# A change to a kernel

A Trainium2 kernel in raw Bass. Each change is traced through the code before it is run; then its result is given, and at the end why.

## The inputs

From the reference program:

~~~python
kernel_name = 'mk_xattn_ffn_d2_seqx_r4_e7d21c'
~~~

The reference program's inputs, by name, type and shape:

~~~text
x: float32 [4, 1024, 256]
ctx_1024: float32 [4, 154, 256]
mask_Bx1x1xS2_ik0: int32 [4, 1, 1, 154]
L0_xattn_W: float32 [256, 512]
L0_xattn_b: float32 [256]
L0_ffn_Wg: float32 [8, 256]
L0_ffn_W1: float32 [8, 512, 256]
L0_ffn_W2: float32 [8, 256, 512]
L0_ffn_W3: float32 [8, 512, 256]
L1_xattn_W_out: float32 [256, 256]
L1_ffn_w_gate: float32 [768, 256]
L1_ffn_w_up: float32 [768, 256]
L1_ffn_w_down: float32 [256, 768]
~~~

## The kernel

This version passes the check below. Parts that the changes do not touch are left out, as marked.

~~~python
from contextlib import ExitStack
import numpy as np
# ... lines 3 to 8 stand in the diff
I16 = mybir.dt.int16
U16 = mybir.dt.uint16
ALU = mybir.AluOpType
ACT = mybir.ActivationFunctionType
AX = mybir.AxisListType
P = 128
B, L, D = 4, 1024, 256
N = B * L
NT = N // P
BT = L // P
DC = D // P
S2 = 154
SR = S2 - P
E, CAP, H = 8, 512, 512
HC = H // P
CT = CAP // P
SEG = P // E
ROW = D + E
HEADS, HD = 16, 16
HI = 768
HIC = HI // P
QB = 32
EPS = 1e-5
STEP = 4
NS = NT // STEP
C_ID, C_BLK, C_TRI = 0, P, 2 * P
# ... lines 35 to 40 left out
C_ONE = C_TILE + 2 * P
# ... lines 42 to 62 left out
class Chain:
    def __init__(self, eng, sem):
        self.eng, self.sem, self.n = eng, sem, 0
    def step(self, ins):
        ins.then_inc(self.sem, 1)
        self.n += 1
    def wait(self):
        self.eng.wait_ge(self.sem, self.n)
    def link(self, ins):
        self.step(ins)
        self.wait()
# ... lines 74 to 101 left out
def build(nc, a, out, dump=None):
    with ExitStack() as ctx:
        def sem(name):
            return ctx.enter_context(nc.semaphore(name))
        def sb(stack, name, shape, dt=F32):
            return stack.enter_context(nc.sbuf_tensor(name, shape, dt))
# ... lines 108 to 113 left out
        def global_max(dve, ch, n, turned, at):
            ch.link(dve.tensor_reduce(amax[:], am[:, 0:n], AX.X, ALU.max))
            dve.wait_ge(turned, at + 1)
            ch.link(dve.tensor_reduce(am1[:], bank[3][0:1, 0:P], AX.X, ALU.max))
        def spread_max(pe, chain, turned, first):
            pe.wait_ge(chain, first)
            pe.transpose(bank[3][0:1, 0:P], amax[:], ident).then_inc(turned, 1)
            pe.wait_ge(chain, first + 1)
            pe.matmul(bank[3][:, 512:513], ones[0:1, :], am1[:], start=True, stop=True).then_inc(turned, 1)
        cst = sb(ctx, "cst", [P, C_END])
        ident = cst[:, C_ID:C_ID + P]
        ones = cst[:, C_ONE:C_ONE + P]
        x1 = sb(ctx, "x1", [P, NT, D])
        stats = sb(ctx, "stats", [P, NT, 6])
        mean = sb(ctx, "mean", [P, NT])
        rstd = sb(ctx, "rstd", [P, NT])
# ... lines 130 to 141 left out
        xr = sb(resid, "xr", [P, NT, D])
# ... lines 143 to 147 left out
        scores = sb(l0, "scores", [P, NT, E])
        with ExitStack() as st:
            wx2T = sb(st, "wx2T", [P, DC, D])
            b_bc = sb(st, "b_bc", [P, D])
            ctx_lo = sb(st, "ctx_lo", [P, B, D])
            ctx_hi = sb(st, "ctx_hi", [SR, B, D])
# ... lines 154 to 162 left out
                def _(sp):
                    sp.dma_start(cst[:], a["cst"]).then_inc(cst_in, 16)
                    for b in range(B):
                        sp.dma_start(xr[:, b * BT:(b + 1) * BT, :],
                                     tiles(a["x"])[:, b * BT:(b + 1) * BT, :]).then_inc(x_in[b], 16)
# ... lines 168 to 219 left out
                def _(pool):
                    for b in range(B):
                        pool.wait_ge(x_in[b], 16)
                        pool.wait_ge(bias_bc, b + 1)
                        t = slice(b * BT, (b + 1) * BT)
                        pool.tensor_tensor(x1[:, t, :], xr[:, t, :],
                                           bias[:, b:b + 1, :].broadcast_to([P, BT, D]), ALU.add).then_inc(x1_pre, 1)
        b_xn, b_t, b_xnT, b_mm, b_x1, b_st = (sem(n) for n in ("b_xn", "b_t", "b_xnT", "b_mm", "b_x1", "b_st"))
        b_dve, b_root, b_var = sem("b_dve"), sem("b_root"), sem("b_var")
        with nc.Block() as block:
# ... lines 230 to 252 left out
            def _(pe):
                pe.sem_inc(b_t, 2)
                def turned(s, i):
                    pe.wait_ge(b_xn, s * STEP + STEP)
                    pe.wait_ge(b_xnT, s + 1)
                    for k in range(STEP):
                        for c in range(DC):
                            mm = pe.transpose(bank[i][:, (k * DC + c) * P:(k * DC + c + 1) * P],
                                              xn[i][:, k, c * P:(c + 1) * P], ident)
                    mm.then_inc(b_t, 1)
# ... lines 263 to 285 left out
        with nc.Block() as block:
# ... lines 287 to 315 left out
            def _(pe):
                pe.sem_inc(c_t, 2)
                def turned(s, i):
                    pe.wait_ge(c_xn, s * STEP + STEP)
                    pe.wait_ge(c_xnT, s + 1)
                    for k in range(STEP):
                        for c in range(DC):
                            mm = pe.transpose(bank[i][:, (k * DC + c) * P:(k * DC + c + 1) * P],
                                              xn[i][:, k, c * P:(c + 1) * P], ident)
                    mm.then_inc(c_t, 1)
# ... lines 326 to 335 left out
            def _(act):
                act.sem_inc(c_xnT, 2)
                def copied(s, i):
                    act.wait_ge(c_t, s + 3)
                    act.copy(xnT[i][:].rearrange("p k c t -> p (k c t)"), bank[i][:, :]).then_inc(c_xnT, 1)
                act.preload_act_table(ACT.Exp)
                paired(act, NS, copied)
# ... lines 343 to 455 left out
                def _(act):
                    act.wait_ge(d_dve, 12)
                    act.activation(v[:], sg[:], ACT.Exp, bias=negmax).then_inc(d_act, 1)
# ... lines 459 to 493 left out
        with ExitStack() as st:
# ... lines 495 to 509 left out
            with nc.Block() as block:
                @block.sync
                def _(sp):
                    def weights(e, i):
                        sp.wait_ge(e_y, e + 1)
                        sp.dma_start(w1[i][:], a["w1T"][bass.ds(e, 1)].rearrange("o (c p) h -> p (o c) h", p=P)).then_inc(e_w[i], 16)
                        sp.dma_start(w3[i][:], a["w3T"][bass.ds(e, 1)].rearrange("o (c p) h -> p (o c) h", p=P)).then_inc(e_w[i], 16)
                        sp.dma_start(w2[i][:], a["w2T"][bass.ds(e, 1)].rearrange("o (c p) d -> p (o c) d", p=P)).then_inc(e_w[i], 16)
                    paired(sp, E, weights)
# ... lines 519 to 559 left out
                def _(act):
                    act.sem_inc(e_xc, 1)
                    def copied(e, i):
                        act.wait_ge(e_xT, e + 3)
                        act.copy(xgT[i][:].rearrange("p c t -> p (c t)"), bank[0][:, :]).then_inc(e_xc, 1)
# ... lines 565 to 573 left out
                def _(pe):
                    pe.sem_inc(e_xT, 2)
                    pe.sem_inc(e_y, 2)
                    def turned(e, i):
# ... lines 578 to 602 left out
        with ExitStack() as st:
# ... lines 604 to 608 left out
            f_in = [sem(f"f_in{b}") for b in range(B)]
            f_w, f_dve, f_st, f_root, f_var, f_wq, f_wt = (sem(n) for n in ("f_w", "f_dve", "f_st", "f_root", "f_var", "f_wq", "f_wt"))
            wblk = wn[:].rearrange("p (n q) -> p n q", q=QB)
            with nc.Block() as block:
                @block.sync
                def _(sp):
                    for b in range(B):
                        t = slice(b * BT, (b + 1) * BT)
                        sp.dma_start(xr[:, t, :], tiles(x2_dram)[:, t, :]).then_inc(f_in[b], 16)
                @block.scalar
                def _(act):
                    at = 0
# ... lines 621 to 628 left out
                def _(dve):
                    ch = Chain(dve, f_dve)
                    dve.wait_ge(f_w, 48)
                    ch.link(dve.tensor_reduce(wmax[:], wblk, AX.X, ALU.max, apply_absolute_value=True))
                    ch.link(dve.tensor_scalar(wmax[:], wmax[:], 1.0 / 7, 1e-12, ALU.mult, ALU.max))
                    ch.link(dve.reciprocal(winv[:], wmax[:]))
                    ch.link(dve.tensor_tensor(wi[:].rearrange("p (n q) -> p n q", q=QB), wblk,
                                              winv[:].unsqueeze(2).broadcast_to([P, NW // QB, QB]), ALU.mult))
                    dve.tensor_tensor(wblk, wi[:].rearrange("p (n q) -> p n q", q=QB),
                                      wmax[:].unsqueeze(2).broadcast_to([P, NW // QB, QB]), ALU.mult).then_inc(f_wq, 1)
                    for b in range(B):
                        dve.wait_ge(f_in[b], 16)
                        with dve.Fori(b * BT, (b + 1) * BT, 1) as t:
                            dve.bn_stats(stats[:, t, :], xr[:, t, :]).then_inc(f_st, 1)
                    dve.wait_ge(f_st, NT)
                    norm_variance(dve, ch, stats, mean[:], var[:], tmp[:])
                    dve.engine_nop().then_inc(f_var, 1)
                    dve.wait_ge(f_root, 1)
                    norm_rstd(dve, ch, root[:], var[:], rstd[:], tmp[:])
                    for i, wT in enumerate((wupT, wgateT)):
# ... lines 649 to 653 left out
                        dve.tensor_copy(wdownT[:, g * 3:g * 3 + 3, :], bank[g][:, 0:3 * D].rearrange("p (c d) -> p c d", c=3)).then_inc(f_dve, 1)
                @block.tensor
                def _(pe):
                    pe.wait_ge(f_wq, 1)
                    for i in range(2):
                        for c in range(DC):
                            for n in range(HIC):
                                w = wn[:, i * HIC * D + n * D + c * P:i * HIC * D + n * D + (c + 1) * P]
                                mm = pe.transpose(bank[i * DC + c][:, n * P:(n + 1) * P], w, ident)
                            mm.then_inc(f_wt, 1)
                    pe.wait_ge(f_dve, 18)
                    for g in range(2):
                        for c in range(3):
                            for n in range(DC):
                                at = 2 * HIC * D + n * HI + (g * 3 + c) * P
                                mm = pe.transpose(bank[g][:, c * D + n * P:c * D + (n + 1) * P], wn[:, at:at + P], ident)
                        mm.then_inc(f_wt, 1)
        if dump == 2:
            return finish(nc, out, xr, sem)
# ... lines 673 to 681 stand in the diff
            mk_lo, mk_rr, mk_hi = sb(st, "mk_lo", [P, B], I32), sb(st, "mk_rr", [RR, B], I32), sb(st, "mk_hi", [SR, B], I32)
            va_lo, va_rr, va_hi = sb(st, "va_lo", [P, B]), sb(st, "va_rr", [RR, B]), sb(st, "va_hi", [SR, B])
# ... lines 684 to 717 stand in the diff
                    sp.dma_start(ctx_lo[:], a["ctx"][:, 0:P, :].rearrange("b s d -> s b d")).then_inc(g_in, 16)
                    sp.dma_start(ctx_hi[:], a["ctx"][:, P:S2, :].rearrange("b s d -> s b d")).then_inc(g_in, 16)
                    sp.dma_start(woT[:], a["woT"].rearrange("(c p) e -> p c e", p=P)).then_inc(g_in, 16)
                    sp.dma_start(tailones[:], a["tail"]).then_inc(g_in, 16)
                    sp.dma_start(mk_lo[:], a["maskT"][0:P, :]).then_inc(g_mk, 16)
# ... lines 723 to 763 stand in the diff
                        ch.link(dve.tensor_tensor(bi[:], va[:], anyv[0:n, :], ALU.subtract))
# ... lines 765 to 962 stand in the diff
        MAGIC = 1.5 * 2.0 ** 23
        xqT = x1[:].rearrange("p t d -> p (t d)").rearrange("p (c t) -> p c t", c=DC)
        with ExitStack() as st:
            xn = [sb(st, f"hxn{i}", [P, STEP, D]) for i in range(2)]
            h_x3, h_dve, h_st, h_var, h_root, h_xn, h_am, h_pe, h_xq, h_t, h_xqT = (
                sem("h_" + n) for n in "x3 dve st var root xn am pe xq t xqT".split())
            with nc.Block() as block:
                @block.sync
                def _(sp):
                    for b in range(B):
                        t = slice(b * BT, (b + 1) * BT)
                        sp.dma_start(tiles(x3_dram)[:, t, :], xr[:, t, :]).then_inc(h_x3, 16)
                    sp.wait_ge(h_x3, 16 * B)
                @block.vector
                def _(dve):
                    ch = Chain(dve, h_dve)
                    with dve.Fori(0, NT, 1) as t:
                        dve.bn_stats(stats[:, t, :], xr[:, t, :]).then_inc(h_st, 1)
                    dve.wait_ge(h_st, NT)
                    norm_variance(dve, ch, stats, mean[:], var[:], tmp[:])
                    dve.engine_nop().then_inc(h_var, 1)
                    dve.wait_ge(h_root, 1)
                    norm_rstd(dve, ch, root[:], var[:], rstd[:], tmp[:])
                    def normed(s, i):
                        for k in range(STEP):
                            t = s * STEP + k
                            dve.tensor_scalar(xn[i][:, k, :], xr[:, t, :], mean[:, bass.ds(t, 1)], rstd[:, bass.ds(t, 1)],
                                              ALU.subtract, ALU.mult).then_inc(h_xn, 1)
                    def largest(s, i):
# ... lines 992 to 994 left out
                        dve.tensor_reduce(am[:, bass.ds(s, 1)], xn[i][:], AX.XY, ALU.max,
                                          apply_absolute_value=True).then_inc(h_am, 1)
                    dve.sem_inc(h_am, 2)
# ... lines 998 to 1002 left out
                    ch.link(dve.reciprocal(qs[:, 1:2], qs[:, 0:1]))
                    def quantized(s, i):
# ... lines 1005 to 1007 left out
                        dve.tensor_scalar(xn[i][:], xn[i][:], qs[:, 1:2], MAGIC, ALU.mult, ALU.add).then_inc(h_xq, 1)
                    paired(dve, NS, quantized)
                @block.scalar
                def _(act):
# ... lines 1012 to 1014 left out
                    act.sem_inc(h_xqT, 2)
# ... lines 1016 to 1021 left out
                def _(pe):
                    spread_max(pe, h_dve, h_pe, 13)
                    pe.sem_inc(h_t, 2)
                    def turned(s, i):
# ... lines 1026 to 1041 left out
        for stage, wT in (("up", wupT), ("gate", wgateT)):
            i_mm, i_f, i_am, i_dve, i_pe, i_q = (sem(f"{stage}_" + n) for n in "mm f am dve pe q".split())
            with nc.Block() as block:
                @block.tensor
                def _(pe):
                    pe.sem_inc(i_f, PAIRS)
# ... lines 1048 to 1057 left out
                def _(act):
                    with act.Fori(0, NB_, 1) as s:
                        for j in range(PAIRS):
                            act.wait_ge(i_mm, s * PAIRS + j + 1)
                            act.copy(fb[:, j * 2:j * 2 + 2, bass.ds(s * TB_, TB_)],
                                     bank[j][:].rearrange("p (m t) -> p m t", m=2)).then_inc(i_f, 1)
                @block.vector
                def _(dve):
                    ch = Chain(dve, i_dve)
                    with dve.Fori(0, NB_, 1) as s:
                        for j in range(PAIRS):
                            dve.wait_ge(i_f, s * PAIRS + j + 1 + PAIRS)
                            dve.tensor_reduce(am[:, bass.ds(s * PAIRS + j, 1)], fb[:, j * 2:j * 2 + 2, bass.ds(s * TB_, TB_)],
                                              AX.XY, ALU.max, apply_absolute_value=True).then_inc(i_am, 1)
# ... lines 1072 to 1074 left out
                    at = 2 if stage == "up" else 4
# ... lines 1076 to 1136 left out
                def _(act):
                    act.preload_act_table(ACT.Sigmoid)
                    def sigmoid(n, i):
                        act.wait_ge(k_gq, n + 1)
                        act.wait_ge(k_g, n + 1)
                        act.activation(sg[i], gq[i], ACT.Sigmoid, scale=qs[:, 4:5]).then_inc(k_sg, 1)
                    paired(act, NC, sigmoid)
                @block.tensor
                def _(pe):
                    spread_max(pe, k_dve, k_pe, 1)
                    spread_max(pe, k_dve, k_pe, 1 + 1 + 5 + 1)
        upst.close()
        with ExitStack() as st:
            oi = [sb(st, f"oi{i}", [P, HIC, TB_], I16) for i in range(2)]
            oq = [x1[:].rearrange("p t d -> p (t d)")[:, i * 3072:(i + 1) * 3072].rearrange("p (c t) -> p c t", c=HIC) for i in range(2)]
            x3 = [sb(st, f"x3_{i}", [P, STEP, D]) for i in range(2)]
# ... lines 1153 to 1184 left out
                def _(act):
                    act.sem_inc(m_q, 2)
                    def widened(s, i):
                        act.wait_ge(m_i, s + 1)
                        act.wait_ge(m_mm, s + 1)
                        act.copy(oq[i], oi[i][:]).then_inc(m_q, 1)
                    paired(act, NB_, widened)
# ... lines 1192 to 1208 left out
        def _(sp):
            sp.dma_start(out.rearrange("(t p) d -> p t d", p=P), buf[:]).then_inc(o, 16)
            sp.wait_ge(o, 16)
    return nc
def kernel(x, ctx_1024, mask_Bx1x1xS2_ik0, L0_xattn_W, L0_xattn_b, L0_ffn_Wg, L0_ffn_W1, L0_ffn_W2, L0_ffn_W3,
# ... lines 1214 to 1216 left out
    def turned(w):
        return np.ascontiguousarray(np.swapaxes(np.asarray(w), -1, -2))
# ... lines 1219 to 1238 left out
~~~

## The check

Each version is built for the chip and then run in the instruction-level simulator with its race detector on. The run must end, and the outputs must be finite and agree with the reference within bounds. A version can fail by a data race, a semaphore race, a deadlock, NaN or inf, wrong values, a read of memory that it has not written, or a refusal by the build. The simulator fills memory that was never written with NaN and refuses most reads of bytes that still belong to an earlier tile. The race detector takes semaphore waits and drains, with what follows from them, as order. Queue order serves between TensorE's matmuls and transposes, except in the row-tile case below; on another engine it does not order a compute instruction's write after an earlier compute instruction's read, whatever the distance. It also counts as data races, when nothing orders them, two engines on one PSUM bank and 32-partition quadrant, reads included; two matmuls from different row tiles of one tiling mode into one bank and quadrant; and two Pool instructions in which different Q7 cores both read or both write the same 16 partitions, the cores being counted from each operand's start partition. A wait on an engine's compute instruction covers its earlier compute instructions. Most reads of SBUF or PSUM bytes last written under another tensor's name are refused, padding included.

## Change 1, to the kernel above

~~~diff
--- before.py
+++ after.py
@@ -3,6 +3,7 @@
 import concourse.bass as bass
 from concourse import mybir
 F32 = mybir.dt.float32
+F32R = mybir.dt.float32r
 BF16 = mybir.dt.bfloat16
 I32 = mybir.dt.int32
 U32 = mybir.dt.uint32
@@ -673,9 +674,13 @@
         with ExitStack() as st:
             QT = 4
             QN = QT * P
+            NQ = N // QN
             G, GH = 4, 4
-            HW = 32
             RR = GH * SR
+            SW = 64
+            PR = HEADS // 2
+            MROW = 3 * HD
+            MW = 32
             woT = sb(st, "woT", [P, DC, D])
             ctx_lo = sb(st, "actx_lo", [P, B, D])
             ctx_hi = sb(st, "actx_hi", [SR, B, D])
@@ -684,34 +689,36 @@
             sc_lo, sc_rr = sb(st, "sc_lo", [P, B]), sb(st, "sc_rr", [RR, B])
             bi_lo, bi_rr, bi_hi = sb(st, "bi_lo", [P, B]), sb(st, "bi_rr", [RR, B]), sb(st, "bi_hi", [SR, B])
             anyv = sb(st, "anyv", [P, B])
-            kx_lo = sb(st, "kx_lo", [P, HEADS, HW])
-            kx_hi = sb(st, "kx_hi", [SR, HEADS, HW])
-            K = [sb(st, f"K{i}", [P, G, GH, P]) for i in range(2)]
-            Kr = [sb(st, f"Kr{i}", [P, G, GH, SR]) for i in range(2)]
+            kx = [sb(st, f"kx{n}", [n, HEADS, SW], F32R) for n in (P, SR)]
+            kxb = [sb(st, f"kxb{n}", [n, HEADS, MW], BF16) for n in (P, SR)]
+            K = [sb(st, f"K{i}", [P, PR, 2, P], F32R) for i in range(2)]
+            Kr = [sb(st, f"Kr{i}", [P, PR, RR], F32R) for i in range(2)]
             Kb = [sb(st, f"Kb{i}", [P, G, GH, S2], BF16) for i in range(2)]
-            V = [sb(st, f"V{i}", [P, HEADS, HW]) for i in range(2)]
-            Vr = [sb(st, f"Vr{i}", [RR, G, GH, HW]) for i in range(2)]
-            q = sb(st, "q", [P, QT, HEADS, HW])
-            qb = sb(st, "qb", [P, QT, HEADS, HW], BF16)
+            V = [sb(st, f"V{i}", [P, PR, 2, 2 * HD]) for i in range(2)]
+            Vr = [sb(st, f"Vr{i}", [RR, G, GH, HD]) for i in range(2)]
+            mcol = [sb(st, f"mcol{i}", [P, 4]) for i in range(2)]
+            ones2 = sb(st, "ones2", [P, 2, 2 * HD])
+            tailones = sb(st, "tailones", [RR, GH * HD])
+            q = sb(st, "q", [P, QT, HEADS, HD])
+            qb = sb(st, "qb", [P, QT, HEADS, MW], BF16)
+            qx = sb(st, "qx", [P, QT, HEADS, SW], F32R)
             qTb = sb(st, "qTb", [P, QT, G, P], BF16)
-            qT = sb(st, "qT", [P, G, QT, P])
+            qT = sb(st, "qT", [P, PR, QT, P], F32R)
             pr = [sb(st, f"pr{i}", [P, QN]) for i in range(2)]
-            o_sb = sb(st, "o_sb", [P, G, QN])
-            mcol = [sb(st, f"mcol{i}", [P, 4]) for i in range(2)]
-            rec = sb(st, "rec", [P, HEADS])
-            att = [sb(st, f"att{i}", [P, D]) for i in range(2)]
-            attT = [sb(st, f"attT{i}", [P, DC, P]) for i in range(2)]
-            tailones = sb(st, "tailones", [RR, GH * HD])
+            rec = sb(st, "rec", [P, QN])
+            attT = [sb(st, f"attT{i}", [P, QN]) for i in range(2)]
             identb = sb(st, "identb", [P, P], BF16)
-            g_in, g_dve, g_mk, g_any, g_pool = (sem(n) for n in ("g_in", "g_dve", "g_mk", "g_any", "g_pool"))
-            g_mc = sem("g_mc")
+            identr = sb(st, "identr", [P, P], F32R)
+            g_in, g_dve, g_mk, g_any, g_pool, g_set = (sem(n) for n in ("g_in", "g_dve", "g_mk", "g_any", "g_pool", "g_set"))
+            (g_q, g_qb, g_qx, g_tb, g_qTb, g_mx, g_red, g_tf, g_qTa, g_qTd, g_s, g_p, g_pv, g_n, g_pj, g_x3, g_kx, g_kt,
+             g_K, g_mc, g_done, g_go) = (sem("g_" + n) for n in (
+                "q qb qx tb qTb mx red tf qTa qTd s p pv n pj x3 kx kt K mc done go".split()))
             g_vr = [sem(f"g_vr{i}") for i in range(2)]
-            (g_kx, g_kt, g_K, g_v, g_q, g_qb, g_qTb, g_tb, g_mx, g_red, g_tf, g_qT, g_s, g_p, g_pv, g_o, g_ot, g_att,
-             g_at, g_attT, g_pj, g_x3, g_done) = (sem("g_" + n + "_n") for n in (
-                "kx kt K v q qb qTb tb mx red tf qT s p pv o ot att at attT pj x3 done".split()))
             TB, MX, SP_, OO = bank
             half = 512
             units = G * (GH + 1)
+            NKX, NKE = 12, 16
+            MAX_AT = 4
             with nc.Block() as block:
                 @block.sync
                 def _(sp):
@@ -723,41 +730,19 @@
                     sp.dma_start(mk_hi[:], a["maskT"][P:S2, :]).then_inc(g_mk, 16)
                     for h in range(GH):
                         sp.dma_start(mk_rr[h * SR:(h + 1) * SR, :], a["maskT"][P:S2, :]).then_inc(g_mk, 16)
-                    sp.wait_ge(g_pool, 14)
-                    with sp.Fori(0, B // 2, 1) as i:
-                        for b in range(2):
-                            sp.wait_ge(g_done, i * 2 + (b + 1))
-                            for h in range(GH):
-                                sp.dma_start(Vr[b][h * SR:(h + 1) * SR, :, h, 0:HD],
-                                             a["ctx"][bass.ds(i * 2 + b, 1), P:S2, :].rearrange("o s (g h d) -> (o s) g h d", g=G, h=GH)[:, :, h, :]
-                                             ).then_inc(g_vr[b], 16)
+                    sp.wait_ge(g_in, 64)
                 @block.gpsimd
                 def _(pool):
-                    def put(ins):
-                        ins.then_inc(g_pool, 1)
-                    for i in range(2):
-                        put(pool.memset(K[i][:], 0.0))
-                        put(pool.memset(Kr[i][:], 0.0))
-                        put(pool.memset(Kb[i][:], 0.0))
-                        put(pool.memset(V[i][:], 1.0))
-                        put(pool.memset(Vr[i][:], 0.0))
-                        put(pool.memset(kx_lo[:] if i == 0 else kx_hi[:], 0.0))
-                        put(pool.memset(q[:], 0.0) if i == 0 else pool.memset(qb[:], 0.0))
+                    for t in (*K, *Kr, *Kb, *V, *Vr, *kx, *kxb, qx, qb, ones2):
+                        pool.memset(t[:].bitcast(F32) if t.dtype == F32R else t[:], 0.0).then_inc(g_pool, 1)
                 @block.vector
                 def _(dve):
                     ch = Chain(dve, g_dve)
-                    dve.wait_ge(g_pool, 14)
-                    ch.step(dve.memset(kx_lo[:, :, HD:HD + 1], 1.0))
-                    ch.step(dve.memset(kx_hi[:, :, HD:HD + 1], 1.0))
-                    ch.step(dve.memset(qb[:, :, :, HD + 1:HD + 2], 1.0))
-                    ch.step(dve.tensor_copy(identb[:], ident))
-                    dve.wait_ge(g_in, 64)
-                    for i in range(2):
-                        ch.step(dve.tensor_copy(Vr[i][:, :, :, HD:HW],
-                                                tailones[:].unsqueeze(1).broadcast_to([RR, G, GH * HD]).rearrange("r g (h d) -> r g h d", h=GH)))
                     dve.wait_ge(g_mk, 16 * 6)
                     for m, va in ((mk_lo, va_lo), (mk_hi, va_hi), (mk_rr, va_rr)):
                         ch.step(dve.tensor_scalar(va[:], m[:], 0.0, None, ALU.not_equal))
+                    ch.step(dve.tensor_copy(identb[:], ident))
+                    ch.step(dve.tensor_copy(identr[:], ident))
                     dve.wait_ge(g_any, 1)
                     ch.link(dve.tensor_scalar(anyv[:], TB[:, 0:B], 0.0, None, ALU.is_gt))
                     for va, bi, n in ((va_lo, bi_lo, P), (va_hi, bi_hi, SR), (va_rr, bi_rr, RR)):
@@ -765,198 +750,284 @@
                         ch.link(dve.tensor_scalar(bi[:], bi[:], 1e20, None, ALU.mult))
                     for va, s_ in ((va_lo, sc_lo), (va_rr, sc_rr)):
                         ch.link(dve.tensor_scalar(s_[:], va[:], 1.0 / 16, None, ALU.mult))
-                    dve.sem_inc(g_done, 2)
-                    def keys(b, i):
-                        dve.tensor_copy(kx_lo[:, :, 0:HD], ctx_lo[:, bass.ds(b, 1), :].rearrange("p o (h d) -> p (o h) d", d=HD)).then_inc(g_kx, 1)
-                        dve.tensor_copy(kx_hi[:, :, 0:HD], ctx_hi[:, bass.ds(b, 1), :].rearrange("p o (h d) -> p (o h) d", d=HD)).then_inc(g_kx, 1)
-                        dve.tensor_copy(kx_lo[:, :, HD + 1:HD + 2], bi_lo[:, bass.ds(b, 1)].unsqueeze(1).broadcast_to([P, HEADS, 1])).then_inc(g_kx, 1)
-                        dve.tensor_copy(kx_hi[:, :, HD + 1:HD + 2], bi_hi[:, bass.ds(b, 1)].unsqueeze(1).broadcast_to([SR, HEADS, 1])).then_inc(g_kx, 1)
-                        dve.tensor_copy(V[i][:, :, 0:HD], ctx_lo[:, bass.ds(b, 1), :].rearrange("p o (h d) -> p (o h) d", d=HD)).then_inc(g_v, 1)
+                    dve.wait_ge(g_pool, 17)
+                    for t in kx:
+                        ch.step(dve.tensor_copy(t[:, :, MROW:MROW + 1], ones[0:t.shape[0], 0:HEADS].unsqueeze(2)))
+                    ch.step(dve.memset(qb[:, :, :, HD:HD + 1], 1.0))
+                    for h in range(2):
+                        ch.step(dve.memset(ones2[:, h, h * HD:(h + 1) * HD], 1.0))
+                    ch.wait()
+                @block.tensor
+                def _(pe):
+                    pe.wait_ge(g_dve, 3)
+                    pe.matmul(TB[:, 0:B], ones, va_lo[:], start=True, stop=False)
+                    pe.matmul(TB[:, 0:B], ones[0:SR, :], va_hi[:], start=False, stop=True).then_inc(g_any, 1)
+            def blocks(eng, first, key_prep, body):
+                first()
+                with eng.Fori(0, B // 2, 1) as i:
+                    for b in range(2):
+                        bb = i * 2 + b
+                        for r in range(2):
+                            s = bb * 2 + r
+                            body(s, b, r, s + 1 if (b, r) != (1, 1) else i * -4 + 4)
+                            if r == 0:
+                                key_prep(bb + 1, 1 - b, bb + 1 if b == 0 else i * -2 + 2)
+            with nc.Block() as block:
+                @block.sync
+                def _(sp):
+                    def tails(b, i, at):
+                        sp.wait_ge(g_done, b + 1)
+                        for h in range(GH):
+                            sp.dma_start(Vr[i][h * SR:(h + 1) * SR, :, h, :],
+                                         a["ctx"][bass.ds(at, 1), P:S2, :].rearrange("o s (g h d) -> (o s) g h d", g=G, h=GH)[:, :, h, :]
+                                         ).then_inc(g_vr[i], 16)
+                    blocks(sp, lambda: tails(0, 0, 0), tails, lambda s, b, r, nx: None)
+                    sp.wait_ge(g_vr[0], 16 * GH * 3)
+                    sp.wait_ge(g_vr[1], 16 * GH * 2)
+                @block.gpsimd
+                def _(pool):
+                    def keys(b, i, at):
+                        pool.wait_ge(g_kt, b + 1)
+                        pool.wait_ge(g_done, b + 1)
+                        pool.sem_inc(g_go, 1)
+                        for n, (c, bi) in enumerate(((ctx_lo, bi_lo), (ctx_hi, bi_hi))):
+                            k = c[:, bass.ds(at, 1), :].rearrange("p o (h d) -> p (o h) d", d=HD)
+                            pool.tensor_copy(kx[n][:, :, 0:HD], k).then_inc(g_kx, 1)
+                            pool.tensor_copy(kx[n][:, :, HD:2 * HD], k).then_inc(g_kx, 1)
+                            pool.tensor_copy(kxb[n][:, :, 0:HD], k).then_inc(g_kx, 1)
+                            pool.tensor_copy(kxb[n][:, :, HD:HD + 1], bi[:, bass.ds(at, 1)].unsqueeze(1).broadcast_to([bi.shape[0], HEADS, 1])).then_inc(g_kx, 1)
+                            pool.wait_ge(g_kx, b * NKX + n * 5 + 1)
+                            pool.sem_inc(g_go, 1)
+                            pool.tensor_tensor(kx[n][:, :, 2 * HD:3 * HD], k, kx[n][:, :, 0:HD].bitcast(F32), ALU.subtract).then_inc(g_kx, 1)
+                        for h in range(2):
+                            pool.tensor_copy(V[i][:, :, h, h * HD:(h + 1) * HD],
+                                             ctx_lo[:, bass.ds(at, 1), :].rearrange("p o (n h d) -> p (o n) h d", h=2, d=HD)[:, :, h, :]).then_inc(g_kx, 1)
+                    def split(n):
+                        pool.wait_ge(g_q, n * QT + QT)
+                        pool.sem_inc(g_go, 1)
+                        pool.tensor_copy(qb[:, :, :, 0:HD], q[:]).then_inc(g_qb, 1)
+                        pool.tensor_copy(qx[:, :, :, 0:HD], q[:]).then_inc(g_qx, 1)
+                        pool.tensor_copy(qx[:, :, :, 2 * HD:3 * HD], q[:]).then_inc(g_qx, 1)
+                        pool.wait_ge(g_qx, n * 3 + 2)
+                        pool.sem_inc(g_go, 1)
+                        pool.tensor_tensor(qx[:, :, :, HD:2 * HD], q[:], qx[:, :, :, 0:HD].bitcast(F32), ALU.subtract).then_inc(g_qx, 1)
+                    def first():
+                        keys(0, 0, 0)
+                        split(0)
+                    def body(s, b, r, nx):
+                        pool.wait_ge(g_tf, s * QT + QT)
+                        split(s + 1)
+                    blocks(pool, first, keys, body)
+                @block.vector
+                def _(dve):
+                    def keys(b, i, at):
                         for n, col in enumerate((sc_lo, bi_lo, sc_rr, bi_rr)):
                             rows = P if n < 2 else RR
-                            dve.tensor_copy(mcol[i][0:rows, n:n + 1], col[:, bass.ds(b, 1)]).then_inc(g_mc, 1)
-                        dve.wait_ge(g_kt, b + 1)
+                            dve.wait_ge(g_done, b + 1)
+                            dve.tensor_copy(mcol[i][0:rows, n:n + 1], col[:, bass.ds(at, 1)]).then_inc(g_mc, 1)
+                        dve.wait_ge(g_kt, b + 2)
+                        for t, src in enumerate((TB, MX)):
+                            src = src[:].rearrange("p (n s) -> p n s", n=4)
+                            for h in range(2):
+                                rows = slice(h * SW, (h + 1) * SW)
+                                dve.tensor_copy(K[i][rows, 4 * t:4 * t + 4, h, :], src[rows, :, 0:P]).then_inc(g_K, 1)
+                                for o in range(2):
+                                    at_ = (o * 2 + h) * SR
+                                    dve.tensor_copy(Kr[i][rows, :, :].rearrange("p (t n o) r -> p t n o r", t=2, o=2)[:, t, :, o, at_:at_ + SR],
+                                                    src[rows, :, :].rearrange("p (n o) s -> p n o s", o=2)[:, :, o, P:S2]).then_inc(g_K, 1)
                         for h in range(GH):
-                            r = slice(h * HW, (h + 1) * HW)
-                            src = TB[r, :].rearrange("p (g s) -> p g s", g=G)[:, :, 0:S2]
-                            dve.tensor_copy(K[i][r, :, h, :], src[:, :, 0:P]).then_inc(g_K, 1)
-                            dve.tensor_copy(Kr[i][r, :, h, :], src[:, :, P:S2]).then_inc(g_K, 1)
-                            dve.tensor_copy(Kb[i][r, :, h, :], src).then_inc(g_K, 1)
-                    def queries(s):
-                        dve.wait_ge(g_tf, s * 2 + 1)
+                            rows = slice(h * MW, (h + 1) * MW)
+                            dve.tensor_copy(Kb[i][rows, :, h, :], SP_[rows, 0:G * S2 // 2].bitcast(BF16).rearrange("p (g s) -> p g s", g=G)).then_inc(g_K, 1)
+                    def queries(n, at):
+                        dve.wait_ge(g_qb, n + 1)
+                        dve.wait_ge(g_qx, n * 3 + 1)
                         for k in range(QT):
-                            t = s * QT + k
-                            dve.tensor_scalar(q[:, k, :, 0:HD], xr[:, bass.ds(t, 1), :].rearrange("p o (h d) -> p (o h) d", d=HD),
+                            t = at * QT + k
+                            dve.tensor_scalar(q[:, k, :, :], xr[:, bass.ds(t, 1), :].rearrange("p o (h d) -> p (o h) d", d=HD),
                                               mean[:, bass.ds(t, 1)], rstd[:, bass.ds(t, 1)], ALU.subtract, ALU.mult).then_inc(g_q, 1)
-                    def maxima(s):
+                    def maximum(n, m):
+                        dve.wait_ge(g_mx, n * 16 + m + 1)
+                        k, g = m // G, m % G
+                        dve.tensor_reduce(qx[:, k, g * GH:(g + 1) * GH, MROW].rearrange("p (u h) -> p u h", u=2),
+                                          MX[:].rearrange("p (u x) -> p u x", u=2)[:, :, 0:2 * S2].rearrange("p u (h s) -> p u h s", h=2),
+                                          AX.X, ALU.max, negate=True).then_inc(g_red, 1)
+                    def turned(n):
+                        dve.wait_ge(g_tf, n * QT + QT)
+                        dve.tensor_copy(qT[:, :, QT - 1, :], TB[:].rearrange("p (n t) -> p n t", n=PR)).then_inc(g_qTd, 1)
+                    def divided(s, h):
+                        dve.wait_ge(g_pv, s * units + (h + 1) * (units // 2) + 2)
+                        dve.reciprocal(rec[:], OO[:, half:2 * half]).then_inc(g_n, 1)
+                        dve.wait_ge(g_n, s * 4 + h * 2 + 2)
+                        dve.tensor_tensor(attT[h][:], OO[:, 0:half], rec[:], ALU.mult).then_inc(g_n, 1)
+                    def first():
+                        dve.sem_inc(g_red, 1)
+                        dve.sem_inc(g_n, 1)
+                        dve.sem_inc(g_x3, 1)
+                        dve.sem_inc(g_qb, 1)
+                        dve.sem_inc(g_qx, 1)
                         for k in range(QT):
-                            for g in range(G):
-                                for u in range(2):
-                                    n = (k * G + g) * 2 + u
-                                    dve.wait_ge(g_mx, s * 32 + n + 1)
-                                    dve.tensor_reduce(q[:, k, g * GH + u * 2:g * GH + u * 2 + 2, HD],
-                                                      MX[:, u * half:u * half + 2 * S2].rearrange("p (h s) -> p h s", h=2),
-                                                      AX.X, ALU.max, negate=True).then_inc(g_red, 1)
-                    def turned(s):
-                        for f in range(2):
-                            dve.wait_ge(g_tf, s * 2 + f + 2)
-                            dve.tensor_copy(qT[:, :, f * 2:f * 2 + 2, :], TB[:].rearrange("p (k g t) -> p g k t", k=2, g=G)).then_inc(g_qT, 1)
-                    def output(s):
-                        for k in range(QT):
-                            n = s * QT + k
-                            dve.wait_ge(g_ot, n + 1)
-                            o = OO[:, half:2 * half].rearrange("p (h w) -> p h w", w=HW)
-                            dve.reciprocal(rec[:], o[:, :, HD]).then_inc(g_att, 1)
-                            dve.wait_ge(g_att, n * 2 + 1)
-                            dve.tensor_tensor(att[k % 2][:].rearrange("p (h d) -> p h d", d=HD), o[:, :, 0:HD],
-                                              rec[:].unsqueeze(2).broadcast_to([P, HEADS, HD]), ALU.mult).then_inc(g_att, 1)
-                            dve.wait_ge(g_pj, n + 1)
-                            x = xr[:, bass.ds(n, 1), :].rearrange("p o d -> p (o d)")
-                            dve.tensor_tensor(x, x, TB[:, half:half + D], ALU.add).then_inc(g_x3, 1)
-                    dve.sem_inc(g_tf, 1)
-                    with dve.Fori(0, B // 2, 1) as i:
-                        for b in range(2):
-                            dve.wait_ge(g_done, i * 2 + (b + 1))
-                            keys(i * 2 + b, b)
-                            for r in range(2):
-                                s = (i * 2 + b) * 2 + r
-                                queries(s)
-                                maxima(s)
-                                turned(s)
-                                output(s)
+                            dve.tensor_scalar(q[:, k, :, :], xr[:, k, :].rearrange("p (h d) -> p h d", d=HD),
+                                              mean[:, k:k + 1], rstd[:, k:k + 1], ALU.subtract, ALU.mult).then_inc(g_q, 1)
+                        keys(0, 0, 0)
+                        for m in range(16):
+                            maximum(0, m)
+                        turned(0)
+                    def body(s, b, r, nx):
+                        n = s + 1
+                        dve.wait_ge(g_x3, s + 1)
+                        queries(n, nx)
+                        done = units // 2 - MAX_AT
+                        for m in range(done):
+                            maximum(n, m)
+                        divided(s, 0)
+                        for m in range(done, 16):
+                            maximum(n, m)
+                        divided(s, 1)
+                        turned(n)
+                        dve.wait_ge(g_pj, s + 1)
+                        x = xr[:, bass.ds(s * QT, QT), :]
+                        dve.tensor_tensor(x, x, OO[:].rearrange("p (k d) -> p k d", k=QT), ALU.add).then_inc(g_x3, 1)
+                    blocks(dve, first, keys, body)
                 @block.scalar
                 def _(act):
                     act.preload_act_table(ACT.Exp)
-                    def cast(s):
-                        act.wait_ge(g_q, s * QT + QT)
-                        act.copy(qb[:, :, :, 0:HD], q[:, :, :, 0:HD]).then_inc(g_qb, 1)
-                        act.wait_ge(g_tb, s + 1)
+                    def cast(n):
+                        act.wait_ge(g_tb, n + 1)
                         act.copy(qTb[:].rearrange("p k g t -> p (k g t)"), TB[:].bitcast(BF16)).then_inc(g_qTb, 1)
-                    def weights(s, b):
+                    def turned(n):
+                        for f in range(QT - 1):
+                            act.wait_ge(g_tf, n * QT + f + 1)
+                            act.copy(qT[:, :, f, :], (MX, TB)[f % 2][:].rearrange("p (n t) -> p n t", n=PR)).then_inc(g_qTa, 1)
+                    def first():
+                        act.sem_inc(g_p, 2)
+                        cast(0)
+                        turned(0)
+                    def body(s, b, r, nx):
+                        if r == 0:
+                            act.wait_ge(g_mc, s * 2 + 4)
                         for n in range(units):
-                            g, h = n // (GH + 1), n % (GH + 1)
+                            h = n % (GH + 1)
                             act.wait_ge(g_s, s * units + n + 1)
                             act.wait_ge(g_pv, s * units + n + 1)
                             rows, at = (P, 0) if h < GH else (RR, 2)
                             act.activation(pr[n % 2][0:rows, :], SP_[0:rows, (n % 2) * half:(n % 2 + 1) * half], ACT.Exp,
                                            bias=mcol[b][0:rows, at + 1:at + 2], scale=mcol[b][0:rows, at:at + 1]).then_inc(g_p, 1)
-                            if h == GH:
-                                act.wait_ge(g_pv, s * units + n + 3)
-                                act.copy(o_sb[:, g, :], OO[:, 0:half]).then_inc(g_o, 1)
-                    def back(s):
-                        for k in range(QT):
-                            n = s * QT + k
-                            act.wait_ge(g_at, n + 1)
-                            act.copy(attT[k % 2][:].rearrange("p c t -> p (c t)"), TB[:, 0:D]).then_inc(g_attT, 1)
-                    with act.Fori(0, B // 2, 1) as i:
-                        for b in range(2):
-                            act.wait_ge(g_mc, i * 8 + b * 4 + 4)
-                            for r in range(2):
-                                s = (i * 2 + b) * 2 + r
-                                cast(s)
-                                weights(s, b)
-                                back(s)
+                            if n == 1:
+                                cast(s + 1)
+                        turned(s + 1)
+                    blocks(act, first, lambda b, i, at: None, body)
                 @block.tensor
                 def _(pe):
-                    pe.wait_ge(g_dve, 9)
-                    pe.matmul(TB[:, 0:B], ones, va_lo[:], start=True, stop=False)
-                    pe.matmul(TB[:, 0:B], ones[0:SR, :], va_hi[:], start=False, stop=True).then_inc(g_any, 1)
-                    pe.sem_inc(g_pv, 2)
-                    def keys(b, i):
-                        pe.wait_ge(g_kx, b * 4 + 4)
+                    def keys(b, i, at):
+                        pe.wait_ge(g_kx, b * NKX + NKX)
+                        for n in range(PR):
+                            dst = (TB, MX)[n // 4][:].bitcast(F32R)[:, (n % 4) * 256:(n % 4) * 256 + S2]
+                            two = [t[:, 2 * n:2 * n + 2, :].rearrange("p h w -> p (h w)") for t in kx]
+                            pe.transpose(dst[:, 0:P], two[0], identr[:])
+                            pe.transpose(dst[:, P:S2], two[1], identr[0:SR, 0:SR])
                         for g in range(G):
-                            pe.transpose(TB[:, g * 256:g * 256 + P], kx_lo[:, g * GH:(g + 1) * GH, :].rearrange("p h w -> p (h w)"), ident)
-                            mm = pe.transpose(TB[:, g * 256 + P:g * 256 + S2], kx_hi[:, g * GH:(g + 1) * GH, :].rearrange("p h w -> p (h w)"),
-                                              ident[0:SR, 0:SR])
+                            dst = SP_[:, g * S2 // 2:(g + 1) * S2 // 2].bitcast(BF16)
+                            four = [t[:, g * GH:(g + 1) * GH, :].rearrange("p h w -> p (h w)") for t in kxb]
+                            pe.transpose(dst[:, 0:P], four[0], identb[:])
+                            mm = pe.transpose(dst[:, P:S2], four[1], identb[0:SR, 0:SR])
                         mm.then_inc(g_kt, 1)
-                    def scores(s, i):
-                        pe.wait_ge(g_qb, s + 1)
+                    def turn_bf16(n):
+                        pe.wait_ge(g_qb, n + 2)
                         for k in range(QT):
                             for g in range(G):
                                 mm = pe.transpose(TB[:].bitcast(BF16)[:, (k * G + g) * P:(k * G + g + 1) * P],
                                                   qb[:, k, g * GH:(g + 1) * GH, :].rearrange("p h w -> p (h w)"), identb[:])
                         mm.then_inc(g_tb, 1)
-                        pe.wait_ge(g_qTb, s + 1)
-                        for k in range(QT):
-                            for g in range(G):
-                                for u in range(2):
-                                    n = (k * G + g) * 2 + u
-                                    pe.wait_ge(g_red, s * 32 + n + 1)
-                                    pe.matmul(MX[:, u * half:u * half + 2 * S2], qTb[:, k, g, :],
-                                              Kb[i][:, g, u * 2:u * 2 + 2, :].rearrange("p h s -> p (h s)"),
-                                              start=True, stop=True).then_inc(g_mx, 1)
-                    def turned(s):
-                        pe.wait_ge(g_red, s * 32 + 34)
-                        for f in range(2):
-                            if f:
-                                pe.wait_ge(g_qT, s * 2 + 1)
-                            for k in range(2):
-                                for g in range(G):
-                                    mm = pe.transpose(TB[:, (k * G + g) * P:(k * G + g + 1) * P],
-                                                      q[:, f * 2 + k, g * GH:(g + 1) * GH, :].rearrange("p h w -> p (h w)"), ident)
+                    def maximum(n, i, m):
+                        k, g = m // G, m % G
+                        if m == 0:
+                            pe.wait_ge(g_qTb, n + 1)
+                        pe.wait_ge(g_red, n * 16 + m + 1)
+                        for u in range(2):
+                            mm = pe.matmul(MX[:, u * half:u * half + 2 * S2], qTb[:, k, g, :],
+                                           Kb[i][:, g, u * 2:u * 2 + 2, :].rearrange("p h s -> p (h s)"), start=True, stop=True)
+                        mm.then_inc(g_mx, 1)
+                    def turn(n):
+                        pe.wait_ge(g_qx, n * 3 + 4)
+                        pe.wait_ge(g_red, n * 16 + 17)
+                        for f in range(QT):
+                            if f >= 2:
+                                pe.wait_ge(g_qTa, n * 3 + f - 1)
+                            for m in range(PR):
+                                mm = pe.transpose((MX, TB)[f % 2][:].bitcast(F32R)[:, m * P:(m + 1) * P],
+                                                  qx[:, f, 2 * m:2 * m + 2, :].rearrange("p h w -> p (h w)"), identr[:])
                             mm.then_inc(g_tf, 1)
-                        pe.wait_ge(g_qT, s * 2 + 2)
-                    def attend(s, i):
+                    def first():
+                        pe.sem_inc(g_kt, 1)
+                        pe.sem_inc(g_done, 2)
+                        pe.sem_inc(g_pv, 2)
+                        keys(0, 0, 0)
+                        pe.wait_ge(g_K, NKE)
+                        turn_bf16(0)
+                        for m in range(16):
+                            maximum(0, 0, m)
+                        turn(0)
+                    def body(s, b, r, nx):
                         def score(n):
                             g, h = n // (GH + 1), n % (GH + 1)
-                            if n >= 2:
-                                pe.wait_ge(g_p, s * units + n - 1)
+                            pe.wait_ge(g_p, s * units + n + 1)
                             dst = SP_[:, (n % 2) * half:(n % 2 + 1) * half]
-                            moving = qT[:, g, :, :].rearrange("p k t -> p (k t)")
                             if h < GH:
-                                mm = pe.matmul(dst, K[i][:, g, h, :], moving, start=True, stop=True)
+                                at = g * GH + h
+                                mm = pe.matmul(dst, K[b][:, at // 2, at % 2, :], qT[:, at // 2, :, :].rearrange("p k t -> p (k t)"),
+                                               start=True, stop=True)
                             else:
-                                mm = pe.matmul(dst[0:RR, :], Kr[i][:, g, :, :].rearrange("p h s -> p (h s)"), moving, start=True, stop=True)
+                                for o in range(2):
+                                    mm = pe.matmul(dst[0:RR, :], Kr[b][:, 2 * g + o, :], qT[:, 2 * g + o, :, :].rearrange("p k t -> p (k t)"),
+                                                   start=(o == 0), stop=(o == 1))
                             mm.then_inc(g_s, 1)
                         def values(n):
                             g, h = n // (GH + 1), n % (GH + 1)
-                            pe.wait_ge(g_p, s * units + n + 1)
-                            if h == 0:
-                                pe.wait_ge(g_o, s * G + g + 1)
+                            pe.wait_ge(g_p, s * units + n + 3)
+                            if n == 0:
+                                pe.wait_ge(g_x3, s + 1)
+                            if n % (units // 2) == 0:
+                                pe.wait_ge(g_n, s * 4 + n // (units // 2) * 2 + 1)
                             if h < GH:
-                                mm = pe.matmul(OO[h * HW:(h + 1) * HW, 0:half], V[i][:, g * GH + h, :], pr[n % 2][:, :],
-                                               start=True, stop=False, skip_group_check=True)
+                                at = g * GH + h
+                                rows = slice(at % 8 // 2 * 32, at % 8 // 2 * 32 + 32)
+                                for o, w in enumerate((V[b][:, at // 2, at % 2, :], ones2[:, at % 2, :])):
+                                    mm = pe.matmul(OO[rows, o * half:(o + 1) * half], w, pr[n % 2][:, :], start=(at % 2 == 0), stop=False,
+                                                   skip_group_check=True)
                             else:
-                                mm = pe.matmul(OO[:, 0:half], Vr[i][:, g, :, :].rearrange("r h w -> r (h w)"), pr[n % 2][0:RR, :],
-                                               start=False, stop=True, skip_group_check=True)
+                                rows = slice(g % 2 * 64, g % 2 * 64 + 64)
+                                for o, w in enumerate((Vr[b][:, g, :, :].rearrange("r h d -> r (h d)"), tailones[:])):
+                                    mm = pe.matmul(OO[rows, o * half:(o + 1) * half], w, pr[n % 2][0:RR, :], start=False, stop=True,
+                                                   skip_group_check=True)
                             mm.then_inc(g_pv, 1)
+                        pe.wait_ge(g_qTa, s * 3 + 3)
+                        pe.wait_ge(g_qTd, s + 1)
+                        if r == 0:
+                            pe.wait_ge(g_vr[b], s * 16 - 32 * b + 64)
                         score(0)
                         for n in range(units):
+                            if n == 1:
+                                turn_bf16(s + 1)
                             if n + 1 < units:
                                 score(n + 1)
+                            if n >= MAX_AT:
+                                maximum(s + 1, b if r == 0 else 1 - b, n - MAX_AT)
                             values(n)
-                    def project(s):
-                        pe.wait_ge(g_o, s * G + G + 1)
+                        turn(s + 1)
+                        pe.wait_ge(g_n, s * 4 + 5)
                         for k in range(QT):
-                            n = s * QT + k
-                            for g in range(G):
-                                mm = pe.transpose(OO[:, half + g * P:half + (g + 1) * P], o_sb[:, g, k * P:(k + 1) * P], ident)
-                            mm.then_inc(g_ot, 1)
-                            pe.wait_ge(g_att, n * 2 + 2)
                             for c in range(DC):
-                                mm = pe.transpose(TB[:, c * P:(c + 1) * P], att[k % 2][:, c * P:(c + 1) * P], ident)
-                            mm.then_inc(g_at, 1)
-                            pe.wait_ge(g_attT, n + 1)
-                            for c in range(DC):
-                                mm = pe.matmul(TB[:, half:half + D], attT[k % 2][:, c, :], woT[:, c, :], start=(c == 0), stop=(c == DC - 1))
-                            mm.then_inc(g_pj, 1)
-                            pe.wait_ge(g_x3, n + 1)
-                    pe.sem_inc(g_red, 2)
-                    pe.sem_inc(g_o, 1)
-                    with pe.Fori(0, B // 2, 1) as i:
-                        for b in range(2):
-                            bb = i * 2 + b
-                            keys(bb, b)
-                            pe.wait_ge(g_K, bb * 12 + 12)
-                            pe.wait_ge(g_v, bb + 1)
-                            pe.wait_ge(g_vr[b], i * 64 + 64)
-                            for r in range(2):
-                                s = bb * 2 + r
-                                scores(s, b)
-                                turned(s)
-                                attend(s, b)
-                                project(s)
+                                mm = pe.matmul(OO[:, k * D:(k + 1) * D], attT[c][:, k * P:(k + 1) * P], woT[:, c, :],
+                                               start=(c == 0), stop=(c == DC - 1))
+                        mm.then_inc(g_pj, 1)
+                        if r == 1:
                             pe.sem_inc(g_done, 1)
+                    def next_keys(b, i, at):
+                        pe.wait_ge(g_qTa, b * 6)
+                        pe.wait_ge(g_qTd, b * 2)
+                        keys(b, i, at)
+                        pe.wait_ge(g_K, b * NKE + NKE)
+                    blocks(pe, first, next_keys, body)
         if dump == 3:
             return finish(nc, out, xr, sem)
         QMAX = 32767.0
~~~

### Trace

1. Hunks in order.
 - Line 3: adds `F32R`.
 - Sizes: `HW` goes; `SW`, `PR` (8), `MROW` (48), `MW` (32) come.
 - Tiles: `kx`, `K`, `Kr`, `qx`, `qT`, `identr` become F32R; `kxb`, `ones2` are new; `V`, `Vr`, `q`, `rec`, `attT` change shape; `o_sb`, `att` go. The semaphore list is rewritten.
 - First block: 17 memsets, masks, constants, `g_any`.
 - `blocks` helper and second block: SP loads tails, Pool prepares keys and splits queries, DVE evacuates and divides, ACT does exp and copies, PE runs scores of s beside maxima of s+1. Banks: TB, MX, SP_, OO.

2. Memsets: `(*K, *Kr, *Kb, *V, *Vr, *kx, *kxb, qx, qb, ones2)` is 2·7+3 = 17, and `dve.wait_ge(g_pool, 17)` matches. `g_in` gets four DMAs = 64, which SP awaits; `g_mk` gets 6. PE waits `g_dve` 3, the three `va` steps. F32R tiles are zeroed through an F32 view; `q`, `rec`, `attT`, `pr`, `identr` are written in full before use, and the tail reads `pr` only in 0:RR. For `mcol`, columns 2 and 3 are written in 104 rows and read in 104 rows.

3. Is the arithmetic intact? `kx` holds [hi, hi, lo, 1], `qx` [hi, lo, hi, -max]; the product is hi·hi + lo·hi + hi·lo - max. Columns 49 to 63 stay zero. `kxb` column 16 carries the bias against `qb`'s 1.0. A rounded max is shared by numerator and denominator, so it cancels.

4. Layout of K: pair n of 4 per bank tile, head h in rows 64h; the copy to `K[i][rows, 4t:4t+4, h, :]` agrees. `Kr` column (o·2+h)·26 is the head within group, and `Vr` rows h·26 agree. The tail score sums pairs 2g and 2g+1, each zero in the other's columns. PSUM spans: TB/MX stripes of 256 hold 154; SP_ uses 4·77 = 308 words, 1232 bytes, one bank. The bf16 transposes start at even slots with counts 128 and 26, so the pairwise word rule on the PSUM page of the Trainium skill holds.

5. Accumulation in OO: even head `start=True` on 32 rows, odd head adds (its other 16 columns are zero), tail adds on 64 rows after both pairs. The Trainium skill says the start clears bits per bank and quadrant only; quadrants are disjoint per pair, and `o` selects another bank. Projection packs two k per bank, each group finished before the next start, which clears bits and not data. Even head 8 reuses rows 0:32 at n=10: guarded by `g_n` below.

6. Loop indices: s=0..7. At i=0,b=1,r=1, nx = 4 = s+1; at i=1, 0 (a dummy refill). Key prep: bb=1 gives 2, bb=3 gives 0. All slices stay inside 8 groups and 4 batches. Tails: `g_vr[0]` reaches 64, 128, 192 for batches 0, 2 and dummy; the wait `s*16-32*b+64` gives 64, 64, 128, 128 for bb 0 to 3. Final waits 192 and 128 fit. Refill of a slot waits `g_done` b+1, so PE has passed the earlier wait; no early increment can meet it.

7. `pe.sem_inc(g_done, 1)` sits after the projection with no wait on it. The Trainium skill warns that a sequencer increment is no completion of earlier matmuls. Does it free `V`, `Vr`, `mcol` too early? PE earlier passed `pe.wait_ge(g_n, s*4+5)`; DVE gives that only after `g_pv` s·20+22, all values done, which in turn follow all exps. The protected reads are complete; the projection, which reads `attT` and `woT`, may still run.

8. Keys counts: Pool 5+5+2 = 12 = NKX; sub waits b·12+1 and b·12+6, the first hi copies. DVE: 2·2·3+4 = 16 = NKE. `g_kt` starts at 1; Pool b+1 means the previous transposes finished, DVE b+2 this one's. TB and MX before `keys(bb+1)`: `g_qTa` 6(bb+1) and `g_qTd` 2(bb+1), equal to turns 0..2bb+1. SP_: value 19 awaited exp 19. After keys PE waits `g_K`, so no score meets DVE in SP_.

9. Queries: `g_qx` starts at 1, 3 per split. The wait n·3+2 is the first copy; could DVE's initial increment be late and blur it? Pool first waits `g_q` 4, which DVE raises after that sem_inc. `queries(n)` awaits all three Pool increments of n-1 and its `qb` copy. Overwriting `qx` and `qb` awaits `g_tf` s·4+4, after both transposes have read them; DVE's column 48 awaits `g_mx`, also behind the turn.

10. Exps: `g_p` and `g_pv` begin at 2. Score n waits n+1 (exp n-2 done), exp n waits `g_pv` n+1 (values n-2), values wait n+3 (exp n). For s=0: n=0 needs 1, 1, 3; n=10 needs 11, 11, 13; n=19 needs 20, 20, 22. The two halves of SP_ are separate banks.

11. Circular waits in the middle? PE at n=1 waits `g_qb` s+3: Pool split(s+1) needs `g_tf` of turn s (past) and DVE queries(s+1), which need only `g_x3` s+1. ACT does exp 0 and 1, then cast; PE issued score 1 at n=0 and turn_bf16 before score 2. Maxima run m=0..5 at n=4..9; DVE takes 6, then divides half 0 on `g_pv` 12. PE at n=10 issues maximum 6 (needs red 7 local, supplied), then values(10) waits `g_n` 3, supplied by that divide. DVE then takes 6..15, divides half 1 on 22, copies turn f=3, waits `g_pj`. PE's turn needs all 16 reductions, which precede. No cycle appears.

12. TB and MX in turn: f=0 after all reductions; f=2 after copy of f=0, f=3 after copy of f=1; TB's bf16 reader finished since maximum 0 awaited `g_qTb`. Next body waits `g_qTa` s·3+3 and `g_qTd` s+1 before TB or MX is touched. `qT` is rewritten only after `g_tf`, behind all scores of s.

13. DVE write after own read: `rec` in half 1 follows half 0's multiply through `g_n` 3, values, `g_pv`. `attT` follows `g_pj`. `xr` add on tile s follows the query read by the same chain. Pool's rewrite of `kx` after its subtract follows `g_kt`, which PE gave after all 12. OO's add on DVE is awaited by `g_x3` at values(0).

14. Operands: no Pool operand is in PSUM; each DVE instruction has one PSUM input. F32R pairs with F32R in scores and transposes, outputs viewed F32R; values stay F32. The max reduction writes F32R, a 4-byte type, without summing. Every F32R matmul operand comes from a converting copy, subtraction or reduction. Space: attention tiles grow about 22 KiB to roughly 114 KiB; the outer total cannot be formed from printed lines.

15. No fault was followed to an end. The riskiest access is Pool and DMA refilling `V` and `Vr` behind the loose `g_done` increment, closed by `pe.wait_ge(g_n, s * 4 + 5)`. Remaining doubt lies in the build: space and the F32R rules. The forecast is a pass.

Verdict before the run: it passes the check (chance of passing: 77 in 100).

### Result

The version passed the check.

## Why change 1 passed

A near version read memory that it had not written, or went out of bounds:

~~~text
RuntimeError: Attempt to read data for sbuf tensor Vr0 (id: 108) accessed memory that's potentially conflicting with
  - yw1 (line 108, 
~~~

From that version to this one:

~~~diff
--- before.py
+++ after.py
@@ -734,5 +734,5 @@
                 @block.gpsimd
                 def _(pool):
-                    for t in (*K, *Kr, *Kb, *V, *kx, *kxb, qx, qb, ones2):
+                    for t in (*K, *Kr, *Kb, *V, *Vr, *kx, *kxb, qx, qb, ones2):
                         pool.memset(t[:].bitcast(F32) if t.dtype == F32R else t[:], 0.0).then_inc(g_pool, 1)
                 @block.vector
@@ -751,5 +751,5 @@
                     for va, s_ in ((va_lo, sc_lo), (va_rr, sc_rr)):
                         ch.link(dve.tensor_scalar(s_[:], va[:], 1.0 / 16, None, ALU.mult))
-                    dve.wait_ge(g_pool, 15)
+                    dve.wait_ge(g_pool, 17)
                     for t in kx:
                         ch.step(dve.tensor_copy(t[:, :, MROW:MROW + 1], ones[0:t.shape[0], 0:HEADS].unsqueeze(2)))
~~~

`Vr` is where it could most easily have broken. Each tail DMA fills one diagonal block, `Vr[i][h * SR:(h + 1) * SR, :, h, :]`: 26 rows by 16 columns of head h in each group. The tail matmul in `values` reads all four heads' columns in all 104 rows, `Vr[b][:, g, :, :]`. The 12 off-diagonal blocks of each group must be zero, and no DMA writes them. The memset loop over `(*K, *Kr, *Kb, *V, *Vr, *kx, *kxb, qx, qb, ones2)` does, once. Refills touch only the diagonal, so the zeros last.

The near version left `*Vr` out and waited for 15 instead of 17. Its message names a read of `Vr0` that conflicts with `yw1`, an earlier tile. That fits the off-diagonal bytes; the message as printed names no instruction, so the tail matmul is the likely reader. The deciding rule is the stated check: most reads of bytes still belonging to another tensor's name are refused.

`dve.wait_ge(g_pool, 17)` covers all 2·5+2·2+3 memsets before DVE leaves the first block. SP's first `tails` DMA stands in the next block, so the order also rests on the block boundary, whose code is not printed.

On a chip. No chip run of this version is shown, and a pass in the simulator leaves that open.

The trace in hindsight. The forecast was right. Step 2 counted the 17 memsets and step 4 placed `Vr` rows, but no step asked who writes the off-diagonal blocks of `Vr`, where the near version broke; step 15 ranked the refill order instead.

Step 11, "need only `g_x3` s+1": `queries` also waits `g_qb` n+1 and `g_qx` n·3+1, both met by the previous split. Step 14, "Every F32R matmul operand comes from a converting copy, subtraction or reduction": zero regions of `K`, `Kr`, `kx` and `qx` come from the memset through `bitcast(F32)`. Step 14, "each DVE instruction has one PSUM input": the `tensor_scalar` from `xr` has none.

Step 14, "outputs viewed F32R": this holds for the F32R transposes, while the score matmuls write plain `SP_` slices. Step 2, "F32R tiles are zeroed through an F32 view": `qT` is F32R and not in the memset loop; the copies on ACT and DVE write it in full.

The pass settles step 15's build doubts, space and F32R rules.

To carry over. When DMAs fill only the diagonal blocks of a tile that a matmul reads whole, find the instruction that writes the remaining blocks under that tile's name, and check that the wait count includes it.
